# Moving the transposed row maxima out of the score ring into spare columns of the denominator bank, with the sync engine's load order reworked

A Trainium2 kernel in raw Bass, reviewed for correctness before it was run.

## The reference

~~~python
import numpy as np
import jax
import jax.numpy as jnp
def _softmax(x, axis=-1):
    return jax.nn.softmax(x, axis=axis)
def _gelu(x):
    return jax.nn.gelu(x, approximate=True)
def _silu(x):
    return jax.nn.silu(x)
def _sigmoid(x):
    return jax.nn.sigmoid(x)
def _layernorm(x, axis=-1, eps=1e-05):
    m = jnp.mean(x, axis=axis, keepdims=True)
    v = jnp.var(x, axis=axis, keepdims=True)
    return (x - m) / jnp.sqrt(v + eps)
def _scatter_add(tgt, idx, src, axis=0):
    return tgt.at[idx].add(src)
def _segment_sum(src, seg, n):
    return jax.ops.segment_sum(src, seg, n)
kernel_name = 'mk_xattn_seq_d1_seqx_r8_1ea554'
def setup_inputs(seed: int=0):
    np.random.seed(seed)
    _w = jnp.asarray
    def _rec_inputs():
        import jax
        import jax.numpy as jnp
        _rk = jax.random.key(seed)
        x = -0.000125 + 0.9999 * jax.random.normal(jax.random.fold_in(_rk, 1), (32, 56, 512), jnp.float32)
        _lenS = 56 - jax.random.randint(jax.random.fold_in(_rk, 7), (32,), 0, max(1, 56 // 4) + 1, jnp.int32)
        _lenS2 = 1500 - jax.random.randint(jax.random.fold_in(_rk, 8), (32,), 0, max(1, 1500 // 4) + 1, jnp.int32)
        _ctx_4096P = jax.random.normal(jax.random.fold_in(_rk, 11), (32, 16, 512), jnp.float32)
        _ctx_4096c = jax.random.dirichlet(jax.random.fold_in(_rk, 511), 0.3 * jnp.ones((16,), jnp.float32), (32, 1500))
        _ctx_4096t = jnp.einsum('bsk,bkd->bsd', _ctx_4096c, _ctx_4096P)
        _ctx_4096t = _ctx_4096t * jax.lax.rsqrt(jnp.mean(jnp.square(_ctx_4096t)) + 1e-12) * 0.953939
        ctx_4096 = 0.000227908 + 0.99994 * (_ctx_4096t + 0.3 * jax.random.normal(jax.random.fold_in(_rk, 611), (32, 1500, 512), jnp.float32))
        _validS = jnp.arange(56)[None, :] < _lenS[:, None]
        _validS2 = jnp.arange(1500)[None, :] < _lenS2[:, None]
        _causal = jnp.tril(jnp.ones((56, 56), dtype=bool))
        mask_BxS2_bf1 = jnp.ones((32, 1500), dtype=bool)
        return (x, ctx_4096, mask_BxS2_bf1)
    x, ctx_4096, mask_BxS2_bf1 = _rec_inputs()
    def _L0_xattn_setup():
        import jax, jax.numpy as jnp
        import numpy as np
        HIDDEN = 512
        HEADS = 32
        HEAD_DIM = HIDDEN // HEADS
        LN_EPS = 1e-05
        def _split_heads(x):
            B, S, _ = x.shape
            return x.reshape(B, S, HEADS, HEAD_DIM).transpose(0, 2, 1, 3)
        key = jax.random.key(seed)
        ks = jax.random.split(key, 7)
        B, S, SLOTS = (2, 512, 128)
        hidden_states = jax.random.normal(ks[0], (B, S, HIDDEN), dtype=jnp.float32)
        memory_keys = jax.random.normal(ks[1], (B, SLOTS, HIDDEN), dtype=jnp.float32)
        memory_values = jax.random.normal(ks[2], (B, SLOTS, HIDDEN), dtype=jnp.float32)
        attention_mask = jnp.ones((B, SLOTS), dtype=jnp.bool_)
        Wq = jax.random.normal(ks[3], (HIDDEN, HIDDEN), dtype=jnp.float32) / np.sqrt(HIDDEN)
        Wout = jax.random.normal(ks[4], (HIDDEN, HIDDEN), dtype=jnp.float32) / np.sqrt(HIDDEN)
        ln_gamma = jnp.ones((HIDDEN,), dtype=jnp.float32)
        ln_beta = jnp.zeros((HIDDEN,), dtype=jnp.float32)
        return dict(hidden_states=hidden_states, memory_keys=memory_keys, memory_values=memory_values, attention_mask=attention_mask, Wq=Wq, Wout=Wout, ln_gamma=ln_gamma, ln_beta=ln_beta)
    _L0_xattn_all = _L0_xattn_setup()
    _L0_xattn_in = {k: v for k, v in _L0_xattn_all.items() if k in ('Wq', 'Wout', 'ln_gamma', 'ln_beta')}
    del _L0_xattn_all
    return {'x': x, 'ctx_4096': ctx_4096, 'mask_BxS2_bf1': mask_BxS2_bf1, 'L0_xattn_Wq': _L0_xattn_in['Wq'], 'L0_xattn_Wout': _L0_xattn_in['Wout'], 'L0_xattn_ln_gamma': _L0_xattn_in['ln_gamma'], 'L0_xattn_ln_beta': _L0_xattn_in['ln_beta']}
def reference(x, ctx_4096, mask_BxS2_bf1, L0_xattn_Wq, L0_xattn_Wout, L0_xattn_ln_gamma, L0_xattn_ln_beta):
    import jax
    import jax.numpy as jnp
    def _L0_xattn_ref(hidden_states, memory_keys, memory_values, attention_mask, Wq, Wout, ln_gamma, ln_beta):
        import jax, jax.numpy as jnp
        import numpy as np
        HIDDEN = 512
        HEADS = 32
        HEAD_DIM = HIDDEN // HEADS
        LN_EPS = 1e-05
        def _split_heads(x):
            B, S, _ = x.shape
            return x.reshape(B, S, HEADS, HEAD_DIM).transpose(0, 2, 1, 3)
        residual = hidden_states
        mu = jnp.mean(hidden_states, axis=-1, keepdims=True)
        var = jnp.var(hidden_states, axis=-1, keepdims=True)
        x = (hidden_states - mu) * jax.lax.rsqrt(var + LN_EPS) * ln_gamma + ln_beta
        Q = _split_heads(x @ Wq.T)
        K = _split_heads(memory_keys)
        V = _split_heads(memory_values)
        scale = HEAD_DIM ** (-0.5)
        scores = jnp.einsum('bhsd,bhtd->bhst', Q, K) * scale
        mask = attention_mask[:, None, None, :]
        scores = jnp.where(mask, scores, -jnp.inf)
        probs = jax.nn.softmax(scores, axis=-1)
        attn = jnp.einsum('bhst,bhtd->bhsd', probs, V)
        B, _, S, _ = attn.shape
        attn = attn.transpose(0, 2, 1, 3).reshape(B, S, HIDDEN)
        out = attn @ Wout.T
        return residual + out
    x = _L0_xattn_ref(x, ctx_4096, ctx_4096, mask_BxS2_bf1, L0_xattn_Wq, L0_xattn_Wout, L0_xattn_ln_gamma, L0_xattn_ln_beta)
    return x
_drawn_inputs = setup_inputs
def setup_inputs(seed=0):
    import zlib
    import numpy as np
    out = dict(_drawn_inputs(seed))
    spreads = {'L0_xattn_ln_gamma': (1.0, 0.2), 'L0_xattn_ln_beta': (0.0, 0.315)}
    factors = {}
    for name, (base, spread) in spreads.items():
        noise = np.random.default_rng([zlib.crc32(name.encode()), seed]).standard_normal(out[name].shape)
        drawn = base * np.exp(spread * noise) if base else spread * noise
        out[name] = jnp.asarray(drawn.astype(out[name].dtype))
    for name, factor in factors.items():
        out[name] = (out[name] * factor).astype(out[name].dtype)
    return out
~~~

## The kernel before

This version passed the check below.

~~~python
import concourse.bass as bass
from concourse import mybir
from contextlib import ExitStack
F32 = mybir.dt.float32
BF16 = mybir.dt.bfloat16
U8 = mybir.dt.uint8
ALU = mybir.AluOpType
ACT = mybir.ActivationFunctionType
AX_X = mybir.AxisListType.X
BATCH, QUERIES, HIDDEN = 32, 56, 512
CONTEXT, HEADS, HEAD_DIM = 1500, 32, 16
SCALE = float(HEAD_DIM) ** -0.5
LN_EPS = 1e-5
MASKED = 1e38
LOWEST = -3e38
BLOCKS, TILES_R, ROW = 4, 4, 32
PAIRS = BLOCKS * TILES_R
PAIR_Q = 2 * QUERIES
BANK_Q = BLOCKS * PAIR_Q
CHUNKS, CHUNK, LANES = 3, 4, 125
SLOTS = CHUNKS * CHUNK
KEYS = CHUNK * LANES
MAX_TILES = CHUNKS * PAIRS
AHEAD = 8
PROBS = 4
SUMS = SLOTS // 3
INVERT_AT = [(3, 3), (4, 0), (4, 2), (4, 3)]
ROWS_SLOT = 10
OUT_PARTS = 4
OUT_COLS = HIDDEN // OUT_PARTS
OUT_AT = [(0, 10), (1, 1), (1, 3), (1, 4)]
DIVIDE_AT = 1
TOKENS = BATCH * QUERIES
UNIT_TILES = [1, 3, 4, 4, 4]
UNIT_AT = [sum(UNIT_TILES[:u]) for u in range(len(UNIT_TILES))]
UNITS = len(UNIT_TILES)
TILES_FROM_UNIT = 2
STD_AFTER = [("q", 0, 3), ("x", 1, 3), ("q", 1, 0), ("q", 1, 1)]
LN_TILES = sum(UNIT_TILES)
FILL_BANKS = [0, 1, 2, 3, 5]
CONSTS = 10
def slot_tiles(b, k):
    at = AHEAD + 4 * k
    of, t = (b + 1, at) if at < MAX_TILES else (b + 2, at - MAX_TILES)
    return [("tile", of, t + n) for n in range(4)] if of < BATCH else []
def slot_others(b, k):
    units = [("rows", b + 1)] if k == ROWS_SLOT and b + 1 < BATCH else []
    if (b % 2, k) in OUT_AT and b > 1:
        units += [("out", b // 2 - 1, OUT_AT.index((b % 2, k)))]
    return units
FIRST_TILES = [("tile", 0, t) for t in range(MAX_TILES)] + [("tile", 1, t) for t in range(AHEAD)]
RING = FIRST_TILES + [("rows", 0)]
RING += [unit for b in range(BATCH) for k in range(SLOTS) for unit in slot_tiles(b, k) + slot_others(b, k)]
RING += [("out", BATCH // 2 - 1, part) for part in range(OUT_PARTS)]
RING_AT = {unit: n for n, unit in enumerate(RING)}
TAKEN_AT = {unit: n for n, unit in enumerate(unit for unit in RING if unit[0] != "rows")}
def build(nc, x, kt, ctx, mask_lanes, mask_rows, wq_t, wout_t, gamma, beta, out):
    with ExitStack() as stack:
        def sb(name, shape, dt=F32):
            return stack.enter_context(nc.sbuf_tensor(name, shape, dt))
        def sem(name):
            return stack.enter_context(nc.semaphore(name))
        mask_add = nc.dram_tensor("mask_add", [BATCH, CONTEXT], BF16, kind="Internal").ap()
        kT = sb("kT", [128, 2, CHUNKS, BLOCKS, CHUNK, LANES])
        v = sb("v", [128, CHUNKS, CHUNK, HIDDEN])
        probs = sb("probs", [128, PROBS, TILES_R, BANK_Q])
        sums = sb("sums", [128, 2, TILES_R, BANK_Q])
        qT = sb("qT", [128, BLOCKS, TOKENS])
        qd = sb("qd", [128, 2, BLOCKS, PAIR_Q])
        qdb = sb("qdb", [128, 2, BLOCKS, PAIR_Q], BF16)
        woutT = sb("woutT", [128, BLOCKS, HIDDEN])
        mask_bias = sb("mask_bias", [128, BATCH * SLOTS])
        mask_tile = sb("mask_tile", [128, 2, CONTEXT], BF16)
        masked = sb("masked", [128, 2, KEYS], BF16)
        tile_max = sb("tile_max", [128, CHUNKS, PAIRS])
        neg_max = sb("neg_max", [128, TILES_R, ROW])
        max_rows = sb("max_rows", [128, 2, BLOCKS, PAIR_Q], BF16)
        den_inv = sb("den_inv", [128, BLOCKS, QUERIES])
        own = sb("own", [128, 2, BLOCKS, QUERIES])
        heads = sb("heads", [128, BLOCKS, QUERIES])
        attnT = sb("attnT", [128, BLOCKS, PAIR_Q])
        x_res = sb("x_res", [128, HIDDEN])
        result = sb("result", [128, HIDDEN])
        ident = sb("ident", [128, 128])
        ones = sb("ones", [128, 2, ROW])
        ones_row = sb("ones_row", [128, LANES], BF16)
        block_of = sb("block_of", [128, 8])
        own_head = sb("own_head", [128, 2])
        own_block = sb("own_block", [128, BLOCKS])
        block_sum = sb("block_sum", [128, BLOCKS])
        stats = sb("stats", [128, LN_TILES, 6])
        mean_var = sb("mean_var", [128, LN_TILES, 2])
        rstd = sb("rstd", [128, LN_TILES])
        ln_weights = sb("ln_weights", [128, 2, BLOCKS])
        lanes_u8 = sb("lanes_u8", [128, BATCH * SLOTS], U8)
        rows_u8 = sb("rows_u8", [BATCH, CONTEXT], U8)
        rows_add = sb("rows_add", [BATCH, CONTEXT], BF16)
        probs_flat = probs[:].rearrange("p i r n -> p (i r n)")
        sums_flat = sums[:].rearrange("p i r n -> p (i r n)")
        def x_tile(t):
            if t < 14:
                return probs_flat[0:PAIR_Q, HIDDEN * t:HIDDEN * (t + 1)]
            return v[0:PAIR_Q, 1, t - 14, :]
        xT = [sums_flat[:, BLOCKS * BANK_Q * i:BLOCKS * BANK_Q * (i + 1)].rearrange("p (c n) -> p c n", c=BLOCKS)
              for i in range(2)]
        wqT = v[:, 2]
        ps = stack.enter_context(nc.psum_tensor("ps", [128, 8, 512], F32))
        acc = ps[:, 4, 0:BANK_Q].rearrange("p (g n) -> p g n", g=BLOCKS)
        den = ps[:, 5, 0:BLOCKS * QUERIES].rearrange("p (g n) -> p g n", g=BLOCKS)
        consts = sem("consts")
        x_landed = [sem(f"x_landed{u}") for u in range(UNITS)]
        wq_landed = sem("wq_landed")
        wout_landed = sem("wout_landed")
        ln_landed = sem("ln_landed")
        mask_landed = sem("mask_landed")
        mask_added = sem("mask_added")
        mask_stored = sem("mask_stored")
        ln_stats = sem("ln_stats")
        ln_aggr = sem("ln_aggr")
        var_ready = sem("var_ready")
        std_ready = sem("std_ready")
        rstd_ready = sem("rstd_ready")
        x_normed = sem("x_normed")
        filled = sem("filled")
        drained = sem("drained")
        k_landed = [[sem(f"k_landed{p}{c}") for c in range(CHUNKS)] for p in range(2)]
        v_landed = [sem(f"v_landed{c}") for c in range(CHUNKS)]
        mask_tile_landed = [sem("mask_tile_landed0"), sem("mask_tile_landed1")]
        res_landed = sem("res_landed")
        qdb_ready = sem("qdb_ready")
        qd_ready = sem("qd_ready")
        neg_ready = sem("neg_ready")
        ring_filled = sem("ring_filled")
        ring_taken = sem("ring_taken")
        rows_taken = sem("rows_taken")
        scored = sem("scored")
        exped = sem("exped")
        pv_done = sem("pv_done")
        summed = sem("summed")
        den_done = sem("den_done")
        den_taken = sem("den_taken")
        heads_taken = sem("heads_taken")
        heads_added = sem("heads_added")
        attn_ready = sem("attn_ready")
        result_stored = sem("result_stored")
        def wait_over(eng, semaphore, count):
            if count > 0:
                eng.wait_ge(semaphore, count)
        def filled_past(unit):
            return RING_AT[unit] + 1
        def wait_taken(eng, unit):
            if unit[0] == "rows":
                eng.wait_ge(rows_taken, unit[1] + 1)
            else:
                eng.wait_ge(ring_taken, TAKEN_AT[unit] + 1)
        def bank_of(unit):
            return ps[:, 6 + RING_AT[unit] % 2, :]
        x_rows = x.rearrange("(i b) s n -> i (b s) n", b=2)
        out_rows = out.rearrange("(i b) s n -> i (b s) n", b=2)
        def load_k(sp, b, c):
            sp.dma_start(kT[:, b % 2, c].rearrange("p g k m -> p (g k m)"), kt[b, c]).then_inc(k_landed[b % 2][c], 16)
        def load_v(sp, b, c):
            src = ctx[b, KEYS * c:KEYS * (c + 1), :].rearrange("(m k) n -> m k n", k=CHUNK)
            sp.dma_start(v[0:LANES, c], src).then_inc(v_landed[c], 16)
        def load_mask(sp, b):
            sp.dma_start(mask_tile[0:PAIR_Q, b % 2, :], mask_add[b:b + 1].broadcast_to([PAIR_Q, CONTEXT])
                         ).then_inc(mask_tile_landed[b % 2], 16)
        def load_residual(sp, d):
            if d > 0:
                wait_taken(sp, ("out", d - 1, OUT_PARTS - 1))
            sp.dma_start(x_res[0:PAIR_Q, :], x_rows[d]).then_inc(res_landed, 16)
        def store_result(sp, d):
            wait_taken(sp, ("out", d, OUT_PARTS - 1))
            sp.dma_start(out_rows[d], result[0:PAIR_Q, :]).then_inc(result_stored, 16)
        def ring_bank(pe, unit):
            if RING_AT[unit] >= 2:
                wait_taken(pe, RING[RING_AT[unit] - 2])
            return bank_of(unit)
        def score_tile(pe, unit):
            _, b, t = unit
            c, g, r = t // PAIRS, t % PAIRS // TILES_R, t % TILES_R
            if t == 0:
                pe.wait_ge(qdb_ready, b + 1)
            if t % PAIRS == 0:
                pe.wait_ge(k_landed[b % 2][c], 16 * (b // 2 + 1))
            bank = ring_bank(pe, unit)
            rows = slice(ROW * r, ROW * (r + 1))
            keys = kT[rows, b % 2, c, g].rearrange("p k m -> p (k m)").bitcast(BF16)
            keys = keys.rearrange("p (n h) -> p n h", h=2)[:, :, 1]
            nc.tensor.matmul(bank[0:PAIR_Q, 0:KEYS], qdb[rows, b % 2, g, :], keys,
                             start=True, stop=True).then_inc(ring_filled, 1)
        def turn_rows(pe, unit):
            bank = ring_bank(pe, unit)
            pe.wait_ge(neg_ready, unit[1] + 1)
            nc.tensor.transpose(bank[:, 0:PAIR_Q], neg_max[0:PAIR_Q].rearrange("p r n -> p (r n)"),
                                ident[0:PAIR_Q, 0:PAIR_Q]).then_inc(ring_filled, 1)
        def project_out(pe, unit):
            _, d, part = unit
            bank = ring_bank(pe, unit)
            pe.wait_ge(attn_ready, 2 * d + 2)
            for g in range(BLOCKS):
                mm = nc.tensor.matmul(bank[0:PAIR_Q, 0:OUT_COLS], attnT[:, g, :],
                                      woutT[:, g, OUT_COLS * part:OUT_COLS * (part + 1)],
                                      start=(g == 0), stop=(g == BLOCKS - 1))
            mm.then_inc(ring_filled, 1)
        def begin_scores(pe, b, k):
            if k % CHUNK == 0:
                pe.wait_ge(k_landed[b % 2][k // CHUNK], 16 * (b // 2 + 1))
            if k == 0:
                wait_taken(pe, ("rows", b))
                pe.wait_ge(qd_ready, b + 1)
            wait_over(pe, exped, SLOTS * b + k)
            for r in range(TILES_R):
                rows = slice(ROW * r, ROW * r + BLOCKS)
                nc.tensor.matmul(ps[0:LANES, r, 0:BANK_Q], ones_row[rows, :],
                                 max_rows[rows, b % 2].rearrange("p g n -> p (g n)"),
                                 start=True, stop=False, skip_group_check=True)
        def score_blocks(pe, b, k, blocks):
            for g in blocks:
                for r in range(TILES_R):
                    rows = slice(ROW * r, ROW * (r + 1))
                    mm = nc.tensor.matmul(ps[0:LANES, r, PAIR_Q * g:PAIR_Q * (g + 1)],
                                          kT[rows, b % 2, k // CHUNK, g, k % CHUNK, :], qd[rows, b % 2, g, :],
                                          start=False, stop=True, skip_group_check=True)
                if g == BLOCKS - 1:
                    mm.then_inc(scored, 1)
        def times_values(pe, b, k):
            c = k // CHUNK
            if k % CHUNK == 0:
                pe.wait_ge(v_landed[c], 16 * (b + 1))
            if k == 0:
                wait_over(pe, heads_taken, b)
            for g in range(BLOCKS):
                for r in range(TILES_R):
                    col = 128 * g + ROW * r
                    mm = nc.tensor.matmul(acc[ROW * r:ROW * (r + 1), g, :], v[0:LANES, c, k % CHUNK, col:col + ROW],
                                          probs[0:LANES, k % PROBS, r, PAIR_Q * g:PAIR_Q * (g + 1)],
                                          start=(k == 0 and g == 0), stop=(k == SLOTS - 1),
                                          skip_group_check=True, tile_position=(0, ROW * r))
            mm.then_inc(pv_done, 1)
        def add_denominators(pe, b, j, e):
            if e == 0:
                pe.wait_ge(summed, 2 * (SUMS * b + j) + 2)
            if j == 0 and e == 0:
                wait_over(pe, den_taken, BLOCKS * b)
            for r in range(TILES_R):
                own_q = sums[0:LANES, j % 2, r, :].rearrange("p (g e q) -> p g e q", g=BLOCKS, e=2)[:, :, e, :]
                mm = nc.tensor.matmul(den[ROW * r:ROW * (r + 1), :, :], ones[0:LANES, e, :], own_q,
                                      start=(j == 0 and e == 0), stop=(j == SUMS - 1 and e == 1),
                                      skip_group_check=True, tile_position=(0, ROW * r))
            if e == 1:
                mm.then_inc(den_done, 1)
        def take_unit(dve, unit):
            dve.wait_ge(ring_filled, filled_past(unit))
            if unit[0] == "tile":
                take_tile(dve, unit[1], unit[2], bank_of(unit))
            else:
                add_residual(dve, unit[1], unit[2], bank_of(unit))
        def take_tile(dve, b, t, bank):
            c, j = t // PAIRS, t % TILES_R * BLOCKS + t % PAIRS // TILES_R
            if t == 0:
                dve.wait_ge(mask_tile_landed[b % 2], 16 * (b // 2 + 1))
                wait_over(dve, neg_ready, b)
            nc.vector.tensor_tensor_reduce(
                out=masked[0:PAIR_Q, t % 2, :], in0=bank[0:PAIR_Q, 0:KEYS],
                in1=mask_tile[0:PAIR_Q, b % 2, KEYS * c:KEYS * (c + 1)], scale=1.0, scalar=LOWEST,
                op0=ALU.add, op1=ALU.max, accum_out=tile_max[0:PAIR_Q, c, j:j + 1]).then_inc(ring_taken, 1)
        def take_max(dve, b):
            wait_taken(dve, ("tile", b, MAX_TILES - 1))
            if b > 0:
                dve.wait_ge(ring_filled, filled_past(("rows", b - 1)))
            nc.vector.tensor_reduce(neg_max[0:PAIR_Q, :, 0:BLOCKS],
                                    tile_max[0:PAIR_Q].rearrange("p c (r g) -> p r g c", g=BLOCKS),
                                    AX_X, ALU.max, negate=True).then_inc(neg_ready, 1)
        def add_residual(dve, d, part, bank):
            cols = slice(OUT_COLS * part, OUT_COLS * (part + 1))
            dve.wait_ge(res_landed, 16 * d + 16)
            wait_over(dve, result_stored, 16 * d)
            nc.vector.tensor_tensor(result[0:PAIR_Q, cols], bank[0:PAIR_Q, 0:OUT_COLS], x_res[0:PAIR_Q, cols], ALU.add
                                    ).then_inc(ring_taken, 1)
        def invert_denominators(dve, b, g):
            if g == 0:
                wait_over(dve, attn_ready, b)
                dve.wait_ge(den_done, SUMS * (b + 1))
            nc.vector.reciprocal(den_inv[:, g], den[:, g]).then_inc(den_taken, 1)
        def exp_slot(act, b, k):
            n = SLOTS * b + k
            wait_over(act, pv_done, n - PROBS + 1)
            if n >= PROBS:
                act.wait_ge(summed, 2 * ((n - PROBS) // 3) + (1 if (n - PROBS) % 3 < 2 else 2))
            act.wait_ge(scored, n + 1)
            nc.scalar.activation(probs[0:LANES, k % PROBS], ps[0:LANES, 0:TILES_R, 0:BANK_Q], ACT.Exp,
                                 bias=mask_bias[0:LANES, n:n + 1], scale=SCALE).then_inc(exped, 1)
        def take_heads(act, b):
            act.wait_ge(pv_done, SLOTS * (b + 1))
            wait_over(act, heads_added, b)
            for e in range(2):
                ins = nc.scalar.activation(own[:, e], acc[:, :, QUERIES * e:QUERIES * (e + 1)], ACT.Copy,
                                           scale=own_head[:, e:e + 1])
            ins.then_inc(heads_taken, 1)
        def spread_rows(act, b):
            act.wait_ge(ring_filled, filled_past(("rows", b)))
            if b >= 2:
                act.wait_ge(scored, SLOTS * (b - 1))
            for g in range(BLOCKS):
                ins = nc.scalar.activation(max_rows[:, b % 2, g, :], bank_of(("rows", b))[:, 0:PAIR_Q], ACT.Copy,
                                           scale=own_block[:, g:g + 1])
            ins.then_inc(rows_taken, 1)
        def spread_q(pool, dst, b):
            q = qT[:, :, QUERIES * b:QUERIES * (b + 1)]
            return nc.gpsimd.tensor_tensor(dst[:, b % 2].rearrange("p g (e q) -> p g e q", e=2),
                                           q.unsqueeze(2).broadcast_to([128, BLOCKS, 2, QUERIES]),
                                           own_head[:, :].unsqueeze(1).unsqueeze(3).broadcast_to(
                                               [128, BLOCKS, 2, QUERIES]), ALU.mult)
        def make_qdb(pool, b):
            if b >= 2:
                pool.wait_ge(ring_filled, filled_past(("tile", b - 2, MAX_TILES - 1)))
            spread_q(pool, qdb, b).then_inc(qdb_ready, 1)
        def make_qd(pool, b):
            wait_over(pool, scored, SLOTS * (b - 1))
            spread_q(pool, qd, b).then_inc(qd_ready, 1)
        def sum_three(pool, b, j):
            n, slot = SUMS * b + j, SLOTS * b + 3 * j
            total = sums[0:LANES, j % 2]
            wait_over(pool, den_done, n - 1)
            pool.wait_ge(exped, slot + 2)
            nc.gpsimd.tensor_tensor(total, probs[0:LANES, slot % PROBS], probs[0:LANES, (slot + 1) % PROBS],
                                    ALU.add).then_inc(summed, 1)
            pool.wait_ge(summed, 2 * n + 1)
            pool.wait_ge(exped, slot + 3)
            nc.gpsimd.tensor_tensor(total, total, probs[0:LANES, (slot + 2) % PROBS], ALU.add).then_inc(summed, 1)
        def add_heads(pool, b):
            wait_over(pool, attn_ready, b)
            pool.wait_ge(heads_taken, b + 1)
            nc.gpsimd.tensor_tensor(heads[:], own[:, 0], own[:, 1], ALU.add).then_inc(heads_added, 1)
        def divide_heads(pool, b):
            pool.wait_ge(den_taken, BLOCKS * (b + 1))
            if b % 2 == 0 and b > 0:
                pool.wait_ge(ring_filled, filled_past(("out", b // 2 - 1, OUT_PARTS - 1)))
            pool.wait_ge(heads_added, b + 1)
            at = QUERIES * (b % 2)
            nc.gpsimd.tensor_tensor(attnT[:, :, at:at + QUERIES], heads[:], den_inv[:], ALU.mult).then_inc(attn_ready, 1)
        end = BATCH - 1
        block = stack.enter_context(nc.Block())
        @block.sync
        def _(sp):
            def load_x(u):
                for t in range(UNIT_AT[u], UNIT_AT[u] + UNIT_TILES[u]):
                    sp.dma_start(x_tile(t), x_rows[t]).then_inc(x_landed[u], 16)
            load_x(0)
            for n, weight in enumerate((gamma, beta)):
                sp.dma_start(ln_weights[:, n, :], weight.rearrange("(c p) -> p c", p=128),
                             allow_slow_non_contiguous=True).then_inc(ln_landed, 16)
            sp.dma_start(wqT, wq_t.rearrange("(c p) n -> p c n", p=128)).then_inc(wq_landed, 16)
            sp.dma_start(rows_u8[:, :], mask_rows).then_inc(mask_landed, 16)
            sp.dma_start(lanes_u8[0:LANES, :], mask_lanes).then_inc(mask_landed, 16)
            load_k(sp, 0, 0)
            for u in range(1, UNITS):
                load_x(u)
            load_k(sp, 0, 1)
            load_k(sp, 0, 2)
            sp.wait_ge(mask_added, 1)
            sp.dma_start(mask_add, rows_add[:, :]).then_inc(mask_stored, 16)
            load_k(sp, 1, 0)
            sp.wait_ge(mask_stored, 16)
            load_mask(sp, 0)
            load_mask(sp, 1)
            load_v(sp, 0, 0)
            sp.dma_start(woutT[:, :, :], wout_t.rearrange("(c p) n -> p c n", p=128)).then_inc(wout_landed, 16)
            load_k(sp, 1, 1)
            load_k(sp, 1, 2)
            sp.wait_ge(filled, FILLS)
            load_v(sp, 0, 1)
            load_v(sp, 0, 2)
            for b in range(BATCH):
                if b > 0:
                    if b < end:
                        sp.wait_ge(scored, SLOTS * b)
                        load_k(sp, b + 1, 2)
                    sp.wait_ge(pv_done, SLOTS * b)
                    load_v(sp, b, 2)
                if b < end:
                    sp.wait_ge(pv_done, SLOTS * b + CHUNK)
                    if b + 2 < BATCH:
                        load_k(sp, b + 2, 0)
                    load_v(sp, b + 1, 0)
                    if b + 2 < BATCH:
                        wait_taken(sp, ("tile", b, MAX_TILES - 1))
                        load_mask(sp, b + 2)
                if b % 2 == 1:
                    if b > 1:
                        store_result(sp, b // 2 - 1)
                    load_residual(sp, b // 2)
                if b + 2 < BATCH:
                    sp.wait_ge(scored, SLOTS * b + 2 * CHUNK)
                    load_k(sp, b + 2, 1)
                if b < end:
                    sp.wait_ge(pv_done, SLOTS * b + 2 * CHUNK)
                    load_v(sp, b + 1, 1)
            store_result(sp, BATCH // 2 - 1)
            sp.wait_ge(result_stored, 16 * (BATCH // 2))
        @block.gpsimd
        def _(pool):
            nc.gpsimd.memset(ident[:], 0.0).then_inc(consts, 1)
            pool.wait_ge(consts, 1)
            nc.gpsimd.affine_select(out=ident[:], in_=ident[:], compare_op=ALU.not_equal, fill=1.0, base=0,
                                    pattern=[[-1, 128]], channel_multiplier=1).then_inc(consts, 1)
            nc.gpsimd.memset(block_of[:], 1.0).then_inc(consts, 1)
            pool.wait_ge(consts, 3)
            nc.gpsimd.affine_select(out=block_of[:], in_=block_of[:], compare_op=ALU.is_ge, fill=0.0, base=0,
                                    pattern=[[-HEAD_DIM, 8]], channel_multiplier=1).then_inc(consts, 1)
            pool.wait_ge(consts, 4)
            nc.gpsimd.affine_select(out=block_of[:], in_=block_of[:], compare_op=ALU.is_ge, fill=0.0,
                                    base=HEAD_DIM - 1, pattern=[[HEAD_DIM, 8]],
                                    channel_multiplier=-1).then_inc(consts, 1)
            pool.wait_ge(consts, 5)
            nc.gpsimd.tensor_tensor(block_of[:, 0:4], block_of[:, 0:4], block_of[:, 4:8], ALU.add).then_inc(consts, 1)
            nc.gpsimd.tensor_tensor(block_sum[:], ident[:, 0:BLOCKS], ident[:, 32:32 + BLOCKS], ALU.add).then_inc(consts, 1)
            pool.wait_ge(consts, 7)
            nc.gpsimd.tensor_tensor(block_sum[:], block_sum[:], ident[:, 64:64 + BLOCKS], ALU.add)
            nc.gpsimd.tensor_tensor(own_head[:], block_of[:, 0:2], block_of[:, 2:4], ALU.add).then_inc(consts, 1)
            nc.gpsimd.memset(ones_row[:], 1.0)
            nc.gpsimd.memset(neg_max[:], 0.0)
            nc.gpsimd.memset(ones[:], 0.0).then_inc(consts, 1)
            pool.wait_ge(consts, 9)
            nc.gpsimd.tensor_tensor(own_block[:], block_sum[:], ident[:, 96:96 + BLOCKS], ALU.add)
            nc.gpsimd.memset(ones[:, 0, 0:HEAD_DIM], 1.0)
            nc.gpsimd.memset(ones[:, 1, HEAD_DIM:ROW], 1.0).then_inc(consts, 1)
            pool.wait_ge(consts, CONSTS)
            pool.wait_ge(drained, q_drained(0))
            make_qdb(pool, 0)
            make_qd(pool, 0)
            make_qdb(pool, 1)
            for b in range(BATCH):
                for j in range(SUMS):
                    sum_three(pool, b, j)
                    if j == 0 and b == 0:
                        pool.wait_ge(drained, FILLS)
                    if j == 0 and b < end:
                        make_qd(pool, b + 1)
                    if j == 0 and b > 0:
                        add_heads(pool, b - 1)
                    if j == DIVIDE_AT and b > 0:
                        divide_heads(pool, b - 1)
                    if j == 1 and b + 2 < BATCH:
                        make_qdb(pool, b + 2)
            add_heads(pool, end)
            divide_heads(pool, end)
        @block.vector
        def _(dve):
            def statistics(u):
                dve.wait_ge(x_landed[u], 16 * UNIT_TILES[u])
                tiles = range(UNIT_AT[u], UNIT_AT[u] + UNIT_TILES[u])
                for t in tiles:
                    ins = nc.vector.bn_stats(stats[0:PAIR_Q, t, :], x_tile(t))
                ins.then_inc(ln_stats, 1)
                dve.wait_ge(ln_stats, u + 1)
                for t in tiles:
                    ins = nc.vector.bn_aggr(mean_var[0:PAIR_Q, t, :], stats[0:PAIR_Q, t, :])
                ins.then_inc(ln_aggr, 1)
                dve.wait_ge(ln_aggr, u + 1)
                ts = slice(UNIT_AT[u], UNIT_AT[u] + UNIT_TILES[u])
                nc.vector.tensor_scalar(rstd[0:PAIR_Q, ts], mean_var[0:PAIR_Q, ts, 1], LN_EPS, None,
                                        ALU.add).then_inc(var_ready, 1)
            def normalise(u):
                ts = slice(UNIT_AT[u], UNIT_AT[u] + UNIT_TILES[u])
                dve.wait_ge(std_ready, u + 1)
                nc.vector.reciprocal(rstd[0:PAIR_Q, ts], rstd[0:PAIR_Q, ts]).then_inc(rstd_ready, 1)
                dve.wait_ge(rstd_ready, u + 1)
                for t in range(UNIT_AT[u], UNIT_AT[u] + UNIT_TILES[u]):
                    ins = nc.vector.tensor_scalar(x_tile(t), x_tile(t), mean_var[0:PAIR_Q, t, 0:1],
                                                  rstd[0:PAIR_Q, t:t + 1], ALU.subtract, ALU.mult)
                ins.then_inc(x_normed, 1)
            statistics(0)
            normalise(0)
            dve.wait_ge(mask_landed, 32)
            nc.vector.tensor_scalar(rows_add[:, :], rows_u8[:, :], MASKED, -MASKED, ALU.mult, ALU.add
                                    ).then_inc(mask_added, 1)
            nc.vector.tensor_scalar(mask_bias[0:LANES, :], lanes_u8[0:LANES, :], MASKED, -MASKED, ALU.mult, ALU.add
                                    ).then_inc(mask_added, 1)
            for u in range(1, UNITS):
                statistics(u)
                normalise(u)
            dve.wait_ge(consts, CONSTS)
            for unit in FIRST_TILES[0:MAX_TILES]:
                take_unit(dve, unit)
            take_max(dve, 0)
            for unit in FIRST_TILES[MAX_TILES:]:
                take_unit(dve, unit)
            for b in range(BATCH):
                for k in range(SLOTS):
                    if AHEAD + 4 * k == MAX_TILES and b < end:
                        take_max(dve, b + 1)
                    tiles = slot_tiles(b, k)
                    for n in range(4):
                        if tiles:
                            take_unit(dve, tiles[n])
                        if (k, n) in INVERT_AT and b > 0:
                            invert_denominators(dve, b - 1, INVERT_AT.index((k, n)))
                    for unit in slot_others(b, k):
                        if unit[0] == "out":
                            take_unit(dve, unit)
            for g in range(BLOCKS):
                invert_denominators(dve, end, g)
            for part in range(OUT_PARTS):
                take_unit(dve, ("out", BATCH // 2 - 1, part))
        @block.scalar
        def _(act):
            def std(u):
                ts = slice(UNIT_AT[u], UNIT_AT[u] + UNIT_TILES[u])
                act.wait_ge(var_ready, u + 1)
                nc.scalar.activation(rstd[0:PAIR_Q, ts], rstd[0:PAIR_Q, ts], ACT.Sqrt).then_inc(std_ready, 1)
            std(0)
            act.wait_ge(ln_landed, 32)
            for n, (kind, u, c) in enumerate(FILL_PLAN):
                w = PAIR_Q * UNIT_TILES[u]
                src = ps[:, FILL_BANKS[n % len(FILL_BANKS)], 0:w]
                act.wait_ge(filled, n + 1)
                if kind == "x":
                    nc.scalar.activation(xT[u % 2][:, c, 0:w], src, ACT.Identity, bias=ln_weights[:, 1, c:c + 1],
                                         scale=ln_weights[:, 0, c:c + 1]).then_inc(drained, 1)
                else:
                    nc.scalar.copy(qT[:, c, PAIR_Q * UNIT_AT[u]:PAIR_Q * UNIT_AT[u] + w], src).then_inc(drained, 1)
                if (kind, u, c) in STD_AFTER:
                    std(STD_AFTER.index((kind, u, c)) + 1)
            act.wait_ge(consts, CONSTS)
            spread_rows(act, 0)
            act.wait_ge(mask_added, 2)
            for b in range(BATCH):
                for k in range(SLOTS):
                    exp_slot(act, b, k)
                    if k == 0 and b > 0:
                        take_heads(act, b - 1)
                    if k == ROWS_SLOT and b < end:
                        spread_rows(act, b + 1)
            take_heads(act, end)
        @block.tensor
        def _(pe):
            pe.wait_ge(consts, 2)
            tile = 0
            for n, (kind, u, c) in enumerate(FILL_PLAN):
                w = PAIR_Q * UNIT_TILES[u]
                bank = ps[:, FILL_BANKS[n % len(FILL_BANKS)], 0:w]
                if n >= len(FILL_BANKS):
                    pe.wait_ge(drained, n - len(FILL_BANKS) + 1)
                if kind == "x":
                    if c == 0:
                        pe.wait_ge(x_normed, u + 1)
                    for t in range(UNIT_TILES[u]):
                        mm = nc.tensor.transpose(bank[:, PAIR_Q * t:PAIR_Q * (t + 1)],
                                                 x_tile(UNIT_AT[u] + t)[:, 128 * c:128 * (c + 1)],
                                                 ident[0:PAIR_Q, 0:PAIR_Q])
                    mm.then_inc(filled, 1)
                    continue
                if c == 0:
                    pe.wait_ge(wq_landed, 16)
                    pe.wait_ge(drained, FILL_PLAN.index(("x", u, BLOCKS - 1)) + 1)
                for h in range(BLOCKS):
                    mm = nc.tensor.matmul(bank, wqT[:, h, 128 * c:128 * (c + 1)], xT[u % 2][:, h, 0:w],
                                          start=(h == 0), stop=(h == BLOCKS - 1))
                    if h == BLOCKS - 1:
                        mm.then_inc(filled, 1)
                    for unit in FIRST_TILES[tile:tile + (h + 5) // 4] if u >= TILES_FROM_UNIT else ():
                        score_tile(pe, unit)
                        tile += 1
            pe.wait_ge(drained, FILLS)
            pe.wait_ge(consts, CONSTS)
            turn_rows(pe, ("rows", 0))
            pe.wait_ge(wout_landed, 16)
            for b in range(BATCH):
                for k in range(SLOTS):
                    tiles = slot_tiles(b, k)
                    if tiles:
                        score_tile(pe, tiles[0])
                    begin_scores(pe, b, k)
                    score_blocks(pe, b, k, range(BLOCKS))
                    if tiles:
                        score_tile(pe, tiles[1])
                        score_tile(pe, tiles[2])
                    if k >= 5 and k % 3 != 1:
                        add_denominators(pe, b, (k - 5) // 3, (k - 5) % 3)
                    elif k in (0, 2, 3) and b > 0:
                        add_denominators(pe, b - 1, (k + SLOTS - 5) // 3, (k + SLOTS - 5) % 3)
                    if k > 0:
                        times_values(pe, b, k - 1)
                    elif b > 0:
                        times_values(pe, b - 1, SLOTS - 1)
                    if tiles:
                        score_tile(pe, tiles[3])
                    for unit in slot_others(b, k):
                        if unit[0] == "rows":
                            turn_rows(pe, unit)
                        else:
                            project_out(pe, unit)
            pe.wait_ge(exped, BATCH * SLOTS)
            times_values(pe, end, SLOTS - 1)
            add_denominators(pe, end, SUMS - 2, 1)
            for e in range(2):
                add_denominators(pe, end, SUMS - 1, e)
            for part in range(OUT_PARTS):
                project_out(pe, ("out", BATCH // 2 - 1, part))
FILL_PLAN = [(kind, u, c) for u in range(UNITS) for kind in ("x", "q") for c in range(BLOCKS)]
FILLS = len(FILL_PLAN)
def q_drained(u):
    return FILL_PLAN.index(("q", u, BLOCKS - 1)) + 1
def kernel(**inputs):
    import numpy as np
    import concourse.bacc as bacc
    from concourse.bass_utils import run_bass_kernel_spmd
    nc = bacc.Bacc("TRN2", target_bir_lowering=False, num_devices=1)
    ctx = np.ascontiguousarray(inputs["ctx_4096"])
    mask = np.ascontiguousarray(inputs["mask_BxS2_bf1"]).view(np.uint8)
    keys = ctx.reshape(BATCH, CHUNKS, LANES, CHUNK, BLOCKS, 128)
    lanes = mask.reshape(BATCH, CHUNKS, LANES, CHUNK)
    host = {
        "x": np.ascontiguousarray(inputs["x"]),
        "kt": np.ascontiguousarray(keys.transpose(0, 1, 5, 4, 3, 2)).reshape(BATCH, CHUNKS, 128, BLOCKS * KEYS),
        "ctx": ctx,
        "mask_lanes": np.ascontiguousarray(lanes.transpose(2, 0, 1, 3)).reshape(LANES, BATCH * SLOTS),
        "mask_rows": np.ascontiguousarray(lanes.transpose(0, 1, 3, 2)).reshape(BATCH, CONTEXT),
        "wq_t": np.ascontiguousarray(inputs["L0_xattn_Wq"].T),
        "wout_t": np.ascontiguousarray(inputs["L0_xattn_Wout"].T),
        "gamma": np.ascontiguousarray(inputs["L0_xattn_ln_gamma"]),
        "beta": np.ascontiguousarray(inputs["L0_xattn_ln_beta"]),
    }
    arrays, args = {}, []
    for name, a in host.items():
        arrays[f"in_{name}"] = a
        args.append(nc.dram_tensor(f"in_{name}", a.shape, mybir.dt.from_np(a.dtype), kind="ExternalInput").ap())
    out = nc.dram_tensor("out", [BATCH, QUERIES, HIDDEN], F32, kind="ExternalOutput").ap()
    build(nc, *args, out)
    r = run_bass_kernel_spmd(nc, [arrays], core_ids=[0])
    return r.results[0]["out"]
~~~

## The change

The turned row maxima no longer take a turn in the two-bank ring of PSUM banks 6 and 7. They go to 112 unused columns of bank 5, beside the denominators, through an identity matmul whose `start` flag is set only for the first batch, so an open denominator sum keeps its written bits. The ring then holds only units that VectorE takes, so one index serves both the filled and taken counts. The sync engine also fetches the next keys as soon as their scores are done, and issues the value loads one slot later.

~~~diff
--- before.py
+++ after.py
@@ -43,18 +43,14 @@
     at = AHEAD + 4 * k
     of, t = (b + 1, at) if at < MAX_TILES else (b + 2, at - MAX_TILES)
     return [("tile", of, t + n) for n in range(4)] if of < BATCH else []
 def slot_others(b, k):
-    units = [("rows", b + 1)] if k == ROWS_SLOT and b + 1 < BATCH else []
-    if (b % 2, k) in OUT_AT and b > 1:
-        units += [("out", b // 2 - 1, OUT_AT.index((b % 2, k)))]
-    return units
+    return [("out", b // 2 - 1, OUT_AT.index((b % 2, k)))] if (b % 2, k) in OUT_AT and b > 1 else []
 FIRST_TILES = [("tile", 0, t) for t in range(MAX_TILES)] + [("tile", 1, t) for t in range(AHEAD)]
-RING = FIRST_TILES + [("rows", 0)]
+RING = FIRST_TILES[:]
 RING += [unit for b in range(BATCH) for k in range(SLOTS) for unit in slot_tiles(b, k) + slot_others(b, k)]
 RING += [("out", BATCH // 2 - 1, part) for part in range(OUT_PARTS)]
 RING_AT = {unit: n for n, unit in enumerate(RING)}
-TAKEN_AT = {unit: n for n, unit in enumerate(unit for unit in RING if unit[0] != "rows")}
 def build(nc, x, kt, ctx, mask_lanes, mask_rows, wq_t, wout_t, gamma, beta, out):
     with ExitStack() as stack:
         def sb(name, shape, dt=F32):
             return stack.enter_context(nc.sbuf_tensor(name, shape, dt))
@@ -106,8 +102,9 @@
         wqT = v[:, 2]
         ps = stack.enter_context(nc.psum_tensor("ps", [128, 8, 512], F32))
         acc = ps[:, 4, 0:BANK_Q].rearrange("p (g n) -> p g n", g=BLOCKS)
         den = ps[:, 5, 0:BLOCKS * QUERIES].rearrange("p (g n) -> p g n", g=BLOCKS)
+        rows_bank = ps[:, 5, BLOCKS * QUERIES:BLOCKS * QUERIES + PAIR_Q]
         consts = sem("consts")
         x_landed = [sem(f"x_landed{u}") for u in range(UNITS)]
         wq_landed = sem("wq_landed")
         wout_landed = sem("wout_landed")
@@ -129,8 +126,9 @@
         res_landed = sem("res_landed")
         qdb_ready = sem("qdb_ready")
         qd_ready = sem("qd_ready")
         neg_ready = sem("neg_ready")
+        rows_turned = sem("rows_turned")
         ring_filled = sem("ring_filled")
         ring_taken = sem("ring_taken")
         rows_taken = sem("rows_taken")
         scored = sem("scored")
@@ -148,12 +146,9 @@
                 eng.wait_ge(semaphore, count)
         def filled_past(unit):
             return RING_AT[unit] + 1
         def wait_taken(eng, unit):
-            if unit[0] == "rows":
-                eng.wait_ge(rows_taken, unit[1] + 1)
-            else:
-                eng.wait_ge(ring_taken, TAKEN_AT[unit] + 1)
+            eng.wait_ge(ring_taken, RING_AT[unit] + 1)
         def bank_of(unit):
             return ps[:, 6 + RING_AT[unit] % 2, :]
         x_rows = x.rearrange("(i b) s n -> i (b s) n", b=2)
         out_rows = out.rearrange("(i b) s n -> i (b s) n", b=2)
@@ -188,13 +183,13 @@
             keys = kT[rows, b % 2, c, g].rearrange("p k m -> p (k m)").bitcast(BF16)
             keys = keys.rearrange("p (n h) -> p n h", h=2)[:, :, 1]
             nc.tensor.matmul(bank[0:PAIR_Q, 0:KEYS], qdb[rows, b % 2, g, :], keys,
                              start=True, stop=True).then_inc(ring_filled, 1)
-        def turn_rows(pe, unit):
-            bank = ring_bank(pe, unit)
-            pe.wait_ge(neg_ready, unit[1] + 1)
-            nc.tensor.transpose(bank[:, 0:PAIR_Q], neg_max[0:PAIR_Q].rearrange("p r n -> p (r n)"),
-                                ident[0:PAIR_Q, 0:PAIR_Q]).then_inc(ring_filled, 1)
+        def turn_rows(pe, b):
+            wait_over(pe, rows_taken, b)
+            pe.wait_ge(neg_ready, b + 1)
+            nc.tensor.matmul(rows_bank, neg_max[0:PAIR_Q].rearrange("p r n -> p (r n)"), ident[0:PAIR_Q, 0:PAIR_Q],
+                             start=(b == 0), stop=True, skip_group_check=True).then_inc(rows_turned, 1)
         def project_out(pe, unit):
             _, d, part = unit
             bank = ring_bank(pe, unit)
             pe.wait_ge(attn_ready, 2 * d + 2)
@@ -206,9 +201,9 @@
         def begin_scores(pe, b, k):
             if k % CHUNK == 0:
                 pe.wait_ge(k_landed[b % 2][k // CHUNK], 16 * (b // 2 + 1))
             if k == 0:
-                wait_taken(pe, ("rows", b))
+                pe.wait_ge(rows_taken, b + 1)
                 pe.wait_ge(qd_ready, b + 1)
             wait_over(pe, exped, SLOTS * b + k)
             for r in range(TILES_R):
                 rows = slice(ROW * r, ROW * r + BLOCKS)
@@ -267,9 +262,9 @@
                 op0=ALU.add, op1=ALU.max, accum_out=tile_max[0:PAIR_Q, c, j:j + 1]).then_inc(ring_taken, 1)
         def take_max(dve, b):
             wait_taken(dve, ("tile", b, MAX_TILES - 1))
             if b > 0:
-                dve.wait_ge(ring_filled, filled_past(("rows", b - 1)))
+                dve.wait_ge(rows_turned, b)
             nc.vector.tensor_reduce(neg_max[0:PAIR_Q, :, 0:BLOCKS],
                                     tile_max[0:PAIR_Q].rearrange("p c (r g) -> p r g c", g=BLOCKS),
                                     AX_X, ALU.max, negate=True).then_inc(neg_ready, 1)
         def add_residual(dve, d, part, bank):
@@ -298,13 +293,13 @@
                 ins = nc.scalar.activation(own[:, e], acc[:, :, QUERIES * e:QUERIES * (e + 1)], ACT.Copy,
                                            scale=own_head[:, e:e + 1])
             ins.then_inc(heads_taken, 1)
         def spread_rows(act, b):
-            act.wait_ge(ring_filled, filled_past(("rows", b)))
+            act.wait_ge(rows_turned, b + 1)
             if b >= 2:
                 act.wait_ge(scored, SLOTS * (b - 1))
             for g in range(BLOCKS):
-                ins = nc.scalar.activation(max_rows[:, b % 2, g, :], bank_of(("rows", b))[:, 0:PAIR_Q], ACT.Copy,
+                ins = nc.scalar.activation(max_rows[:, b % 2, g, :], rows_bank, ACT.Copy,
                                            scale=own_block[:, g:g + 1])
             ins.then_inc(rows_taken, 1)
         def spread_q(pool, dst, b):
             q = qT[:, :, QUERIES * b:QUERIES * (b + 1)]
@@ -372,31 +367,31 @@
             sp.wait_ge(filled, FILLS)
             load_v(sp, 0, 1)
             load_v(sp, 0, 2)
             for b in range(BATCH):
+                if 0 < b < end:
+                    sp.wait_ge(scored, SLOTS * b)
+                    load_k(sp, b + 1, 2)
                 if b > 0:
-                    if b < end:
-                        sp.wait_ge(scored, SLOTS * b)
-                        load_k(sp, b + 1, 2)
-                    sp.wait_ge(pv_done, SLOTS * b)
+                    sp.wait_ge(pv_done, SLOTS * b + 1)
                     load_v(sp, b, 2)
+                if b + 2 < BATCH:
+                    sp.wait_ge(scored, SLOTS * b + CHUNK)
+                    load_k(sp, b + 2, 0)
+                    wait_taken(sp, ("tile", b, MAX_TILES - 1))
+                    load_mask(sp, b + 2)
                 if b < end:
-                    sp.wait_ge(pv_done, SLOTS * b + CHUNK)
-                    if b + 2 < BATCH:
-                        load_k(sp, b + 2, 0)
+                    sp.wait_ge(pv_done, SLOTS * b + CHUNK + 1)
                     load_v(sp, b + 1, 0)
-                    if b + 2 < BATCH:
-                        wait_taken(sp, ("tile", b, MAX_TILES - 1))
-                        load_mask(sp, b + 2)
                 if b % 2 == 1:
                     if b > 1:
                         store_result(sp, b // 2 - 1)
                     load_residual(sp, b // 2)
                 if b + 2 < BATCH:
                     sp.wait_ge(scored, SLOTS * b + 2 * CHUNK)
                     load_k(sp, b + 2, 1)
                 if b < end:
-                    sp.wait_ge(pv_done, SLOTS * b + 2 * CHUNK)
+                    sp.wait_ge(pv_done, SLOTS * b + 2 * CHUNK + 1)
                     load_v(sp, b + 1, 1)
             store_result(sp, BATCH // 2 - 1)
             sp.wait_ge(result_stored, 16 * (BATCH // 2))
         @block.gpsimd
@@ -497,10 +492,9 @@
                             take_unit(dve, tiles[n])
                         if (k, n) in INVERT_AT and b > 0:
                             invert_denominators(dve, b - 1, INVERT_AT.index((k, n)))
                     for unit in slot_others(b, k):
-                        if unit[0] == "out":
-                            take_unit(dve, unit)
+                        take_unit(dve, unit)
             for g in range(BLOCKS):
                 invert_denominators(dve, end, g)
             for part in range(OUT_PARTS):
                 take_unit(dve, ("out", BATCH // 2 - 1, part))
@@ -564,9 +558,9 @@
                         score_tile(pe, unit)
                         tile += 1
             pe.wait_ge(drained, FILLS)
             pe.wait_ge(consts, CONSTS)
-            turn_rows(pe, ("rows", 0))
+            turn_rows(pe, 0)
             pe.wait_ge(wout_landed, 16)
             for b in range(BATCH):
                 for k in range(SLOTS):
                     tiles = slot_tiles(b, k)
@@ -576,8 +570,10 @@
                     score_blocks(pe, b, k, range(BLOCKS))
                     if tiles:
                         score_tile(pe, tiles[1])
                         score_tile(pe, tiles[2])
+                    if k == ROWS_SLOT + 1 and b < end:
+                        pe.wait_ge(rows_taken, b + 2)
                     if k >= 5 and k % 3 != 1:
                         add_denominators(pe, b, (k - 5) // 3, (k - 5) % 3)
                     elif k in (0, 2, 3) and b > 0:
                         add_denominators(pe, b - 1, (k + SLOTS - 5) // 3, (k + SLOTS - 5) % 3)
@@ -586,13 +582,12 @@
                     elif b > 0:
                         times_values(pe, b - 1, SLOTS - 1)
                     if tiles:
                         score_tile(pe, tiles[3])
+                    if k == ROWS_SLOT and b < end:
+                        turn_rows(pe, b + 1)
                     for unit in slot_others(b, k):
-                        if unit[0] == "rows":
-                            turn_rows(pe, unit)
-                        else:
-                            project_out(pe, unit)
+                        project_out(pe, unit)
             pe.wait_ge(exped, BATCH * SLOTS)
             times_values(pe, end, SLOTS - 1)
             add_denominators(pe, end, SUMS - 2, 1)
             for e in range(2):
~~~

## The check

The check is the build for the chip, then a run in the instruction-level simulator with its race detector on. The run must end, and the outputs must be finite and agree with the reference within bounds. The ways it can end:

A. it passes
B. a data race: two accesses to the same memory (SBUF, PSUM or DRAM) that nothing orders, a PSUM bank conflict among them
C. a semaphore race: a wait that different increments can meet, or an increment or clear that is not ordered with a wait and can change what the wait sees
D. deadlock or hang: instructions wait on each other for ever, whether the build finds the cycle, the simulator stops, or the run times out
E. NaN or inf turns up in an output or on the way
F. wrong values: finite, but they differ from the reference by more than the check allows
G. a read of memory that was never written or still holds another tile's data, or an access out of bounds
H. the build refuses the kernel: no space, an operand or instruction that the hardware rules do not allow, or a check of the builder such as low-precision accumulation
I. the chip stops the program with an error

## The review, before the run

**Written bits in bank 5 (least trusted place).** `den` holds columns 0–223 and `rows_bank` holds columns 224–335. Both fit in one 2 KiB bank, so they share a zero region.
- `turn_rows(b + 1)` runs at slot 10 of batch b, while the denominator sum of batch b is open. That sum starts at slot 5 and ends at slot 3 of batch b+1. A start flag here would wipe the sum, but `start=(b == 0)` is false for every turn after the first.
- Without a start flag, the matmul must find its own bits clear or it adds to the old maxima. `add_denominators(b, 0, 0)` at slot 5 has start set, with one matmul in each of the four quadrants. Per the Trainium skill's PSUM page, each clears the whole bank width in its quadrant.
- There is one such clear between any two turns: turn(0), clear at (0,5), turn(1) at (0,10), clear at (1,5), turn(2) at (1,10). Every turn therefore overwrites.
- The passing version already relied on this clear. `times_values` starts only at g == 0 and needs columns 112–447 cleared as well.

**Bank 5 collisions and races.**
- ScalarE reads `rows_bank` after `act.wait_ge(rows_turned, b + 1)`. After the turn, PE next writes bank 5 in `add_denominators(b, 2, 0)` at slot 11, behind `pe.wait_ge(rows_taken, b + 2)`. Slot 10 has no denominator call, since 10 % 3 == 1.
- Batch 0's maxima are read before `begin_scores(0, 0)` passes `rows_taken`.
- VectorE reads `den` of batch b-1 around slots 3 and 4 of batch b. PE's start at slot 5 waits for `den_taken` 4b, so the slot-10 turn follows those reads.
- VectorE and ScalarE reads of the bank are ordered both ways through PE: `rows_taken` to `den_done`, and `den_taken` to `rows_turned`.
- The fill phase also uses bank 5. The first turn comes after `pe.wait_ge(drained, FILLS)`.

**neg_max and max_rows.** `take_max(b)` overwrites `neg_max` after `rows_turned` reaches b, meaning turn(b-1) is complete. PE waits for `neg_ready`. `max_rows` keeps its two slots and its `scored` guard.

**Ring counts.** `RING` now holds tiles and outputs only. PE and VectorE both walk it as four tiles, then `slot_others`, then the final outputs. `ring_taken >= RING_AT + 1` is therefore exact, and no lookup of a `("rows", ...)` key remains.

**Deadlock.**
- The turn at (b,10) needs `neg_ready` b+2, which VectorE posts at the head of its slot 10 from tiles taken by slot 9.
- PE's wait at slot 11 needs ScalarE past `exp_slot(b, 10)` and the turn, both already issued.
- Sync's `pv_done` 12b+1 needs `times_values(b, 0)`, whose values were loaded in the previous trip.
- `pv_done` 12b+5 needs chunk 1 of batch b, also loaded in the previous trip. `pv_done` 12b+9 needs chunk 2, issued earlier in the same trip.
- At b = 31 the largest sync wait is 373 of 384.

**Buffers used again by DMA.** `load_k(b+2, 0)` now waits for `scored` 12b+4. That covers the last reads of chunk 0 by slots 0–3, and the score tiles of batch b precede them in PE order. The value waits are one stricter than required. `load_mask(b+2)` still follows the taking of tile (b,47). Each landing semaphore's earlier count has been consumed before the next load is issued.

**Shapes and numerics.** The matmul has K=112, M=128, N=112, with both operands F32. Off-diagonal products are zero times finite values, and unwritten `neg_max` columns were set to zero by memset. The result is rounded to bf16 as before, and the same shift enters both numerator and denominator.

**Builder checks.** `skip_group_check=True` is set on the turn's matmul, which writes in the shared zero region. The output stays inside one bank, and one more semaphore is no strain. A stricter simulator view of an open group in the bank is the remaining doubt.

Chances: A 88%, B 3%, C 1%, D 2%, E 1%, F 3%, G 1%, H 1%, I 0%.

Forecast: A

## The result

The version passed the check. It also gave the right result on a Trainium2 chip.

## Which parts matter

Each of these was run through the same check:

- the change without its part at lines 376 to 502 (from `if b > 0:`) of the kernel before: passed the check

## Why

The version passed, so the question is what keeps the shared bank 5 right.

**Written bits.**
- `den` takes columns 0 to 223 and `rows_bank` columns 224 to 335 of the 512 in the bank. As the Trainium skill's PSUM page states, a start flag clears the bits of the whole bank in the quadrants written, while data stays.
- A turn at slot 10 falls inside an open denominator sum. By `if k >= 5 and k % 3 != 1`, that sum opens at slot 5. It closes at slot 3 of the next batch.
- `start=(b == 0)` keeps every later turn from clearing bits. The only turn that clears comes before the batch loop, when no sum is open.
- The turn must also overwrite rather than add. Between the turn for batch b and the turn for b+1 lies `add_denominators(b, 0, 0)`, where `start=(j == 0 and e == 0)` is true. Its four matmuls, one per `ROW` strip, clear all four quadrants. The 128-partition turn then finds its bits clear.
- The kernel before already depended on such a clear: in `times_values` only `g == 0` starts, and the other three column groups must overwrite.
- Two slips are possible here. A start flag on every turn would make the next denominator matmuls replace the partial sum, which leaves finite wrong denominators. Two turns with no clear between them would add two batches' maxima, a wrong shift that cancels between numerator and denominator unless the exponentials underflow or overflow. Neither was run.

**The move from transpose to matmul.** `nc.tensor.matmul(rows_bank, neg_max…, ident…)` is an ordinary matmul whose start flag is set by the code. The earlier call, `nc.tensor.transpose`, was given no such flag. A transpose kept in this bank was not run.

**ScalarE reading while PE writes.**
- `spread_rows` waits for `rows_turned` b+1, so it reads a finished turn.
- PE's next write to bank 5 after the turn at slot 10 is at slot 11, because 11 % 3 is 2. In code order `pe.wait_ge(rows_taken, b + 2)` stands just before it.
- Other waits do not cover this. `begin_scores` at slot 11 waits for `exped` 12b+11, which `exp_slot(b, 10)` posts, and ScalarE runs `spread_rows` only after that. Without the added wait the read and the write would be unordered in one bank. That was not run.

**VectorE's reads of `den`.** The four inversions for batch b-1 sit at slots 3 and 4 of batch b. PE waits for `den_taken` 4b at slot 5, so the turn at slot 10 comes after them. The next inversions, for batch b, wait for `den_done` 4(b+1), a count that PE reaches only past the `rows_taken` wait.

**`neg_max`.** `take_max(b)` waits for `rows_turned` b, so the turn for b-1 has finished reading. The turn for b waits for `neg_ready` b+1.

**Ring counts.** With rows gone, PE fills and VectorE takes every unit in the order of `RING`. `RING_AT[unit] + 1` is then right for both semaphores.

**Load order.** `load_k(sp, b + 2, 0)` waits for `scored` 12b+4, which covers slots 0 to 3. Score tiles of batch b come earlier in PE order. The value waits each rose by one, so they are only stricter.

**What the runs settle.** The change also passed without its part from line 376 on, which holds the sync reorder and the removed `"out"` test. The move to bank 5 therefore does not need the new load order. That `"out"` test is always true once rows have left the ring. The reorder without the bank move was not run, and no run removed a single wait or flag.

## On a chip

A simulator pass leaves open whether the chip's written bits behave as modelled when one group writes beside an open group in the same bank and quadrant, since the Trainium skill's PSUM page says a mistake there gives wrong numbers with no error. Here the reported Trainium2 run gave the right result, so for these inputs no such mistake reached the output. Its speed is shown by nothing above.

## The review in hindsight

The forecast was right. The deciding step was counting clears between turns: "turn(0), clear at (0,5), turn(1) at (0,10), clear at (1,5), turn(2) at (1,10)". It showed that each turn overwrites; that the open sum survives rests on the review's first bullet, that `start=(b == 0)` is false for every turn after the first. The comparison with `times_values` gave it support from code that had already passed. Finding that slot 10 has no denominator call and that slot 11 has the `rows_taken` wait closed the bank conflict.

Two places were thinner. "Each landing semaphore's earlier count has been consumed before the next load is issued" is stated with no line quoted. For keys, the wait in `begin_scores` on `k_landed` followed by `scored` shows it; for values, `v_landed` followed by `pv_done` does. The review also did not say why the transpose became a plain matmul, though the plain matmul is where the code now sets the start flag.

## What to carry to other kernels

When a second group moves into a PSUM bank that holds an open sum, write down every start flag in that bank in program order. Check that none falls inside the open sum and that exactly the needed clear lies between two uses of the new columns. Then find the next write by PE after each read by another engine and the wait that stands before it, because different columns of one bank still collide in the same quadrant. Look for the order between reads by two other engines as well, since those collide too.
